# A change to a kernel

A Trainium2 kernel in Tile. Each change is traced through the code before it is run; then its result is given, and at the end why.

## The inputs

From the reference program:

~~~python
kernel_name = 'mk_prb_d2_jaxref_r4_85ad11'
~~~

The reference program's inputs, by name, type and shape:

~~~text
L0_attn_encodings: float32 [8, 1024, 256]
L0_attn_attn_W: float32 [256, 768]
L0_attn_attn_b: float32 [768]
L0_attn_out_W: float32 [256, 256]
L0_attn_out_b: float32 [256]
L0_ffn_router_w: float32 [256, 8]
L0_ffn_router_b: float32 [8]
L0_ffn_expert_w: float32 [8, 256, 256]
L0_ffn_expert_b: float32 [8, 256]
L1_attn_W1: float32 [512, 256]
L1_attn_b1: float32 [512]
L1_attn_W2: float32 [256, 512]
L1_attn_b2: float32 [256]
L1_attn_Wq: float32 [256, 256]
L1_attn_Wk: float32 [256, 256]
L1_attn_Wv: float32 [256, 256]
L1_attn_Wo: float32 [256, 256]
L1_ffn_W_exp: float32 [256, 1024]
L1_ffn_b_exp: float32 [1024]
L1_ffn_up_weights: float32 [10, 512, 2, 2]
L1_ffn_up_bias: float32 [1024]
L1_ffn_down_weights: float32 [10, 512, 2, 2]
L1_ffn_W_con: float32 [1024, 256]
L1_ffn_b_con: float32 [256]
L1_ffn_down_bias: float32 [256]
~~~

## The kernel

This version passes the check below. Parts that the changes do not touch are left out, as marked.

~~~python
import itertools
from collections import deque
from contextlib import ExitStack
import concourse.bass as bass
import concourse.tile as tile
from concourse import mybir
from concourse._compat import with_exitstack
F32 = mybir.dt.float32
F32R = mybir.dt.float32r
BF16 = mybir.dt.bfloat16
I32 = mybir.dt.int32
AF = mybir.ActivationFunctionType
# ... lines 13 to 16 left out
NB = 8
NTOK = 1024
D = 256
P = 128
NT = NTOK // P
NTT = NB * NT
NH = 16
NE = 8
NX = NTT + NE - 1
DH = 1024
NST = 10
LN_EPS = 1e-5
EPS = 1e-6
MASKED = -10000.0
# ... lines 31 to 51 stand in the diff
@with_exitstack
def two_layers(ctx: ExitStack, tc: tile.TileContext, a: dict, out: bass.AP):
    nc = tc.nc
    PE, DVE, ACT, POOL, SP = nc.tensor, nc.vector, nc.scalar, nc.gpsimd, nc.sync
    const = ctx.enter_context(tc.tile_pool(name="const", bufs=1, reuse_waits="tile"))
    small = ctx.enter_context(tc.tile_pool(name="small", bufs=2, reuse_waits="tile"))
    dram = ctx.enter_context(tc.tile_pool(name="dram", bufs=1, space=DRAM))
    def load(pool, name, shape, src):
        t = pool.tile(shape, F32, tag=name, name=name)
        SP.dma_start(t, src)
# ... lines 62 to 70 stand in the diff
    iota = cst[:, C_IOTA : C_IOTA + NX]
    identb = const.tile([P, P], BF16, tag="identb", name="identb")
    DVE.tensor_copy(identb, ident)
    negmask = const.tile([P, 512], F32, tag="negmask", name="negmask")
    POOL.memset(negmask[:, : 512 - P], 0.0)
    POOL.tensor_copy(negmask[:, 512 - P :], cst[:, C_NEG : C_NEG + P])
    ones = const.tile([P, P], F32, tag="ones", name="ones")
    POOL.memset(ones, 1.0)
# ... lines 79 to 82 left out
    masked = const.tile([P, 1], F32, tag="masked", name="masked")
    POOL.memset(masked, MASKED)
    bexp = const.tile([P, 8], F32, tag="bexp", name="bexp")
    gate_all = const.tile([P, NTT], F32, tag="gate_all", name="gate_all")
    place = const.tile([P, NTT], I32, tag="place", name="place")
    where = const.tile([P, NX], I32, tag="where", name="where")
    stack0 = [const.tile([P, 4, NTOK], BF16, tag=f"{k}0", name=f"{k}0") for k in "qk"]
    psum = ctx.enter_context(tc.tile_pool(name="psum", bufs=1, space=PSUM))
    roles, turns = {}, {}
    def assign(**to):
        for role, banks in to.items():
            roles[role], turns[role] = banks, itertools.cycle(banks)
    def bank(name, role="ms", shape=(P, 512), dt=F32):
        return psum.tile(list(shape), dt, tag=f"bank{next(turns[role])}", name=name)
    def any_bank(name):
        return bank(name, "any")
    def wide():
        assign(mx=(0, 1, 2), sc=(3, 4, 5), av=(6,), ms=(7,), any=(0, 3, 7, 4, 1, 6, 5, 2))
# ... lines 101 to 108 stand in the diff
    y2_d = spill("y2", [P, NT, D])
    sorted_d = dram.tile([NX * P, D], F32, tag="sorted", name="sorted")
    mixed_d = dram.tile([NX * P, D], F32, tag="mixed", name="mixed")
    ew_d = dram.tile([NE * P, 4 * D], F32, tag="ew", name="ew")
    we_d = dram.tile([P, 2, 2 * DH], F32, tag="we", name="we")
    wc_d = dram.tile([2, DH, D], F32, tag="wc", name="wc")
    def split(src, hi, lo):
        ACT.copy(hi, src)
        DVE.tensor_tensor(lo, src, hi.bitcast(F32), ALU.subtract)
    def pair(pool, shape, tag, name, bufs=None):
        kw = {} if bufs is None else {"bufs": bufs}
        return tuple(
            pool.tile(shape, F32R, tag=tag + s, name=name + s, **kw) for s in ("_h", "_l")
        )
    def weight(pool, stage, name, shape, src):
        if stage is None:
            with tc.tile_pool(name=f"st_{name}", bufs=2, reuse_waits="tile") as p:
                stage = lambda n, name: p.tile([P, n], F32, tag="stage", name=name)
                return weight(pool, stage, name, shape, src)
        hi, lo = pair(pool, shape, name, name)
        for i, s in enumerate(src):
# ... lines 130 to 136 left out
    def stacked(pool, name, rows, k):
# ... lines 138 to 141 left out
        to = 0
# ... lines 143 to 163 left out
    def products(ps, terms, first=None):
# ... lines 165 to 186 left out
    def transposing(src, dst, n):
        for c in range(2):
# ... lines 189 to 191 left out
            split(ps, dst[0][:, c], dst[1][:, c])
# ... lines 193 to 209 left out
    def residue(pool, prt, src, bias, n):
        r = pool.tile([P, 512], F32, tag="res", name=f"res_{n}")
        if bias is None:
            DVE.tensor_tensor(r, src, prt[:, 0], ALU.subtract)
        else:
            DVE.scalar_tensor_tensor(r, src, bias, prt[:, 0], ALU.add, ALU.subtract)
        ACT.copy(prt[:, 1], r)
# ... lines 217 to 224 stand in the diff
        swaps = []
        for s in range(7):
            swap = pool.tile([P, P], F32, tag=f"swap{s}", name=f"swap{s}")
            to = swap.rearrange("p (b e r) -> p b e r", e=2, r=1 << s)
            of = ident.rearrange("p (b e r) -> p b e r", e=2, r=1 << s)
            for i in range(2):
                POOL.tensor_copy(to[:, :, i, :], of[:, :, 1 - i, :])
            swaps.append(swap)
        yield
        def scaled(w, by, n):
            t = small.tile([P, D + 1], F32, tag="bft", name=f"bft_{n}")
            t = t[:, : w.shape[1]]
            ACT.activation(t, w, AF.Copy, scale=by)
            return t
        def within(own, other, stages, n):
            m = None
            for s in stages:
                new = pool.tile([P, 8, P], F32, tag="bfm", name=f"bfm{n}{s}", bufs=2)
                for c in range(0, 8, 4):
                    if m is not None:
                        ps = any_bank(f"bf_{n}_{s}_{c}")
                        PE.matmul(ps, swaps[s], m[:, c : c + 4], start=True, stop=True)
                    for i in range(4):
                        k = c + i
                        one = ident if m is None else m[:, k]
# ... lines 250 to 302 left out
        for c in range(8):
            ps = any_bank(f"bfd_{c}")[:, :D]
            PE.matmul(ps, m[:, c], w[:, c], start=True, stop=True)
            hi, lo = pair(pool, [P, 512], "we", f"wc_{c}", bufs=2)
            split(ps, hi[:, :D], lo[:, :D])
            for k, v in enumerate((hi, lo)):
                SP.dma_start(wc_d[k, c * P : (c + 1) * P], v[:, :D].bitcast(F32))
            yield
    def prepare0(done):
        with ExitStack() as es:
            wp = es.enter_context(tc.tile_pool(name="w0", bufs=1, side="right", reuse_waits="tile"))
            work = es.enter_context(tc.tile_pool(name="wk0", bufs=2, side="right", reuse_waits="tile"))
            def load_x(b, h):
                t = work.tile([P, 4, D], F32, tag="x", name=f"x_{b}_{h}")
                SP.dma_start(
# ... lines 318 to 321 left out
            xs = [load_x(*halves[0])]
            rows = lambda n: [a[n][c * P : (c + 1) * P] for c in range(2)]
            stage = lambda n, name: work.tile([P, n], F32, tag="res", name=name)
            wvr = weight(wp, stage, "wvr0", [P, 2, D + NE], rows("wvr0"))
            bvr = two_rows(wp, "bvr0", [a["bvr0"]])
            bqk = load(wp, "bqk0", [P, 4], a["bqk0"])
            wqk = weight(wp, stage, "wqk0", [P, 2, 512], rows("wqk0"))
# ... lines 329 to 341 stand in the diff
            hot_all = wp.tile([P, NTT, NE], F32, tag="hot_all", name="hot_all")
            def choose(b, logits):
                n = f"a{b}"
                shape = [P, NT, NE]
                top = small.tile([P, NT], F32, tag="top", name=f"top_{n}")
                gates = small.tile(shape, F32, tag="gates", name=f"gates_{n}")
                gate = gate_all[:, b * NT : (b + 1) * NT]
                hot = hot_all[:, b * NT : (b + 1) * NT]
                DVE.tensor_reduce(top, logits, AX.X, ALU.max)
                top_b = top.unsqueeze(2).to_broadcast(shape)
                DVE.tensor_tensor(hot, logits, top_b, ALU.is_equal)
                DVE.tensor_tensor(logits, logits, top_b, ALU.subtract)
                ACT.activation(logits, logits, AF.Exp)
                DVE.tensor_reduce(gate, logits, AX.X, ALU.add)
                DVE.reciprocal(gate, gate)
                DVE.tensor_tensor(hot, hot, desc.unsqueeze(1).to_broadcast(shape), ALU.mult)
                DVE.tensor_reduce(top, hot, AX.X, ALU.max)
                DVE.tensor_tensor(hot, hot, top.unsqueeze(2).to_broadcast(shape), ALU.is_equal)
                DVE.tensor_tensor(gates, hot, gate.unsqueeze(2).to_broadcast(shape), ALU.mult)
                gh = small.tile(shape, F32R, tag="gh", name=f"gh_{n}")
                DVE.tensor_copy(gh, gates)
                for r in (0, 2):
                    POOL.tensor_copy(gates9[:, :, r, :NE], gh.bitcast(F32))
                DVE.tensor_tensor(gates9[:, :, 1, :NE], gates, gh.bitcast(F32), ALU.subtract)
                return SP.dma_start(gates_d[b], gates9.rearrange("p t r e -> p t (r e)"))
            def norm(i):
                b, h = halves[i]
                x = xs[i]
                layernorm(x, x, f"a{b}_{h}")
                SP.dma_start(
                    xn_d[b][h * 512 : (h + 1) * 512].rearrange("(t p) d -> p t d", p=P), x
                )
                xT = pair(work, [P, 2, 512], "xT", f"xT_a{b}_{h}")
                for _ in transposing(x, xT, f"a{b}_{h}"):
                    pass
                return xT
            xT_next = norm(0)
            yield
            for i, (b, h) in enumerate(halves):
                n = f"a{b}_{h}"
# ... lines 382 to 417 stand in the diff
                    cols = slice(h * 512, (h + 1) * 512)
                    for j in range(2):
                        ps = any_bank(f"qk_{n}_{c}_{j}")
                        project(ps, wqk, j * D + c * P, xT, 0)
                        bias = bqk[:, 2 * j + c : 2 * j + c + 1]
                        prt = work.tile([P, 3, 512], BF16, tag="parts", name=f"prt_{n}_{c}_{j}", bufs=3)
                        ACT.activation(prt[:, 0], ps, AF.Identity, bias=bias)
                        residue(work, prt, ps, bias, f"{n}_{c}_{j}")
                        put(parts_d[0][b][j, c][:, :, cols], prt)
                        yield
                    if c == 0 and i + 1 < len(halves):
                        xT_next = norm(i + 1)
                        yield
                if h == 0:
                    last = choose(b, logits)
                    done.append(b)
                    first = b * NX // NB
                    m = (b + 1) * NX // NB - first
                    with tc.issue_after(last.ins):
                        SP.dma_start(
                            sorted_d[first * P : (first + m) * P].rearrange("(k p) d -> p k d", p=P),
                            zeros.to_broadcast([P, m, D]),
                        )
                    yield
            shape = [P, NTT, NE]
            tile8 = lambda name, bufs=None: small.tile(
# ... lines 444 to 450 stand in the diff
            onesb = wp.tile([P, P], BF16, tag="onesb", name="onesb")
            POOL.memset(onesb, 1.0)
            before, total = any_bank("before"), any_bank("total")
            PE.matmul(before, tru, hotb, start=True, stop=True)
            PE.matmul(total, onesb, hotb, start=True, stop=True)
            at, tot = (work.tile(shape, F32, tag="res", name=n) for n in ("at", "tot"))
            ACT.copy(flat(at), before)
            ACT.copy(flat(tot), total)
# ... lines 459 to 462 left out
            while s < NTT:
                new = work.tile(shape, F32, tag="x", name=f"inc_{s}")
                POOL.tensor_copy(new[:, :s], inc[:, :s])
                DVE.tensor_tensor(new[:, s:], inc[:, s:], inc[:, : NTT - s], ALU.add)
                inc = new
                s *= 2
            cnt = small.tile([P, NE], F32, tag="cnt", name="cnt")
            DVE.tensor_scalar(cnt, inc[:, NTT - 1], 1.0 / P, None, ALU.mult)
            there = work.tile([P, NE, NX], F32, tag="parts", name="there", bufs=3)
            shape_x = [P, NE, NX]
            DVE.tensor_tensor(
                there, cnt.unsqueeze(2).to_broadcast(shape_x),
                iota.unsqueeze(1).to_broadcast(shape_x), ALU.is_gt,
            )
            tiles = small.tile([P, NE], F32, tag="tiles", name="tiles")
# ... lines 478 to 486 left out
            start = small.tile([P, NE], F32, tag="start", name="start")
            DVE.tensor_tensor(start, end, tiles, ALU.subtract)
            DVE.tensor_scalar(start, start, float(P), None, ALU.mult)
            DVE.tensor_tensor(at, at, inc, ALU.add)
            DVE.tensor_tensor(at, at, start.unsqueeze(1).to_broadcast(shape), ALU.add)
            DVE.tensor_tensor(at, at, hot_all, ALU.mult)
            pos = small.tile([P, NTT], F32, tag="pos", name="pos")
            DVE.tensor_reduce(pos, at, AX.X, ALU.add)
            DVE.tensor_copy(place, pos)
            DVE.tensor_tensor(
                there, iota.unsqueeze(1).to_broadcast(shape_x),
                end.unsqueeze(2).to_broadcast(shape_x), ALU.is_ge,
            )
            row = small.tile([P, NX], F32, tag="row", name="row")
            DVE.tensor_reduce(row, there.rearrange("p e x -> p x e"), AX.X, ALU.add)
            DVE.tensor_scalar(row, row, float(NE - 1), float(P), ALU.min, ALU.mult)
            DVE.tensor_tensor(row, row, part.to_broadcast([P, NX]), ALU.add)
            DVE.tensor_copy(where, row)
            yield
    def attention(layer, finish_with, ready=lambda b: None):
        causal = layer == 0
        n = "ab"[layer]
        per = 38 if causal else 64
# ... lines 510 to 516 stand in the diff
        def load_stack(u):
            b, g = units[u]
            ready(b)
            c, gg = g // 2, g % 2
            for i in range(2):
                src = parts_d[layer][b][i, c].rearrange("s (d j) f -> (s d) j f", j=8)
                src = src[:, 4 * gg : 4 * gg + 4, :]
                to = 0
                for s0, s1 in SLOTS[i]:
                    m = 16 * (s1 - s0)
                    SP.dma_start(sets[u % NSET][i][to : to + m], src[16 * s0 : 16 * s1])
                    to += m
        def max_step(u, t, k, w, heads):
            q, kk = sets[u % NSET]
            sc = bank(f"mx_{n}_{u}_{t}_{k}_{heads[0]}", "mx")
            diag = causal and k * 512 + w == (t + 1) * P
            for i, j in enumerate(heads):
                PE.matmul(
# ... lines 535 to 538 left out
            for i, j in enumerate(heads):
                top = mms[u][:, t, j, k : k + 1]
                s = sc[:, i * w : (i + 1) * w]
                if diag:
                    junk = small.tile([P, 512], BF16, tag="mxj", name=f"mxj_{n}_{u}_{t}_{k}_{j}")
                    DVE.tensor_tensor_reduce(
                        junk[:, :w], s, negmask[:, 512 - w :], 1.0, -3.0e38, ALU.add, ALU.max, top
                    )
                else:
                    DVE.tensor_reduce(top, s, AX.X, ALU.max)
        def put_max(u):
            mm = mms.pop(u)
            nm = small.tile([P, 4, NT], F32, tag="nm", name=f"nm_{n}_{u}")
            if causal:
                mx = small.tile([P, NT, 4], F32, tag="mxs", name=f"mxs_{n}_{u}")
# ... lines 554 to 563 stand in the diff
            r = small.tile([P, 4, NT], F32, tag="nmr", name=f"nmr_{n}_{u}")
            POOL.tensor_copy(prt[:, 0], nm)
# ... lines 566 to 575 stand in the diff
                    rows[32 * i : 32 * i + 32],
                )
        def max_stream():
            for u in range(len(units)):
                mm = small.tile([P, NT, 4, 2], F32, tag="mm", name=f"mm_{n}_{u}")
                mms[u] = mm
                if causal:
                    POOL.memset(mm[:, 0:4, :, 1], -3.0e38)
                steps = []
                for t in range(NT):
                    top = (t + 1) * P if causal else NTOK
                    for k in range(2):
                        w = min(512, top - k * 512)
                        if w > 0:
                            steps += [(t, k, w, heads) for heads in together(w)]
# ... lines 591 to 597 left out
        steps = itertools.count()
        early = (next(steps) for _ in ahead)
        yield early
        with ExitStack() as es:
            wp = es.enter_context(tc.tile_pool(name=f"wa{n}", bufs=1, reuse_waits="tile"))
            work = es.enter_context(tc.tile_pool(name=f"wka{n}", bufs=2, reuse_waits="tile"))
            for i in range(1, NSET):
                sets.append([
                    wp.tile([P, 4, NTOK], BF16, tag=f"{k}{i}", name=f"{k}{i}{n}") for k in "qk"
                ])
# ... lines 608 to 631 stand in the diff
                sc = bank(f"sc_{n}_{u}_{h}_{kt}_{heads[0]}", "sc")
                for i, j in enumerate(heads):
                    PE.matmul(
                        sc[:, i * w : (i + 1) * w], kk[0:99, j, kt * P : (kt + 1) * P],
                        q[0:99, j, h * 512 + c0 : (h + 1) * 512], start=True, stop=True,
                    )
                p = work.tile([P, 512], F32, tag="p", name=f"p_{n}_{u}_{h}_{kt}_{heads[0]}", bufs=11)
                ACT.activation(p[:, : m * w], sc[:, : m * w], AF.Exp, scale=0.25)
                if causal and kt >= 4 * h:
                    to = p[:, : m * w].rearrange("p (i f) -> p i f", i=m)[:, :, :P]
                    POOL.affine_select(
                        to, to, [[0, m], [1, P]], ALU.is_ge, 0.0, base=0, channel_multiplier=-1,
                    )
# ... lines 645 to 702 stand in the diff
            for i in early:
                if due(i):
                    next(extra, None)
                if i == per + LEAD[layer]:
                    break
            pending = deque()
            now = 0
            for u in range(len(units)):
                b, g = units[u]
                if u + NSET - 1 < len(units):
                    load_stack(u + NSET - 1)
                if u + 1 < len(units):
                    load_values(u + 1)
                for h in range(2):
                    last = 4 * h + 3 if causal else NT - 1
                    cell = {}
                    for kt in range(last + 1):
                        c0 = max(0, kt * P - h * 512) if causal else 0
                        ps4 = []
                        for heads in together(512 - c0):
# ... lines 723 to 732 stand in the diff
                        def block(u=u, h=h, kt=kt, last=last, ps4=ps4, c0=c0, cell=cell):
                            if kt == 0:
# ... lines 735 to 741 stand in the diff
            for _, f in pending:
                f()
            for g in (*later_work, extra):
                for _ in g:
                    pass
    def finish0(wp, work, before):
        ready = []
        def load_half(b, h):
            x = work.tile([P, 4, D], F32, tag="x", name=f"xa_{b}_{h}", bufs=1)
            SP.dma_start(x, a["x"][b, h * 512 : (h + 1) * 512].rearrange("(t p) d -> p t d", p=P))
            g = work.tile([P, 4, 3 * (NE + 1)], F32, tag="gates", name=f"gates_{b}_{h}")
            SP.dma_start(g, gates_d[b][:, 4 * h : 4 * h + 4])
            return x, g
        def finish(b, h, oT, loaded):
            outw, b9 = ready
            x, g = loaded
            gT = work.tile([27, 512], F32R, tag="gT", name=f"gT_{b}_{h}", bufs=1)
            ps = bank(f"gt_{b}_{h}")
            for i in range(4):
                PE.transpose(ps[:27, i * P : (i + 1) * P], g[:, i], ident)
            DVE.tensor_copy(gT, ps[:27, :])
            yield
            for i in range(4):
                ps = bank(f"y_{b}_{h}_{i}")
                products(ps[:, :D], by_token(oT, outw, i), (gT[:, i * P : (i + 1) * P], b9))
                DVE.tensor_tensor(x[:, i, :], ps[:, :D], x[:, i, :], ALU.add)
                yield
            SP.dma_start(x1_d[b][:, 4 * h : 4 * h + 4], x)
        def behind():
            yield from itertools.islice(before, 24)
            rows = [a["outw"][c * P : (c + 1) * P] for c in range(2)]
# ... lines 773 to 776 left out
            with ExitStack() as es:
                pool = es.enter_context(tc.tile_pool(name="wx", bufs=1, side="right", reuse_waits="tile"))
# ... lines 779 to 785 left out
            es = ExitStack()
            w1 = es.enter_context(tc.tile_pool(name="w1", bufs=1, side="right", reuse_waits="tile"))
# ... lines 788 to 853 left out
    def weights1(wp):
        rows = lambda n, k: [a[n][c * P : (c + 1) * P] for c in range(k)]
# ... lines 856 to 860 left out
        with tc.tile_pool(name="st1", bufs=2, reuse_waits="tile") as p:
            stage = lambda n, name: p.tile([P, n], F32, tag="stage", name=name)
            w1t = weight(wp, stage, "w1t", [P, 2, 512], rows("w1t", 2))
            w2t = weight(wp, stage, "w2t", [P, 4, D], rows("w2t", 4))
            wqk = weight(wp, stage, "wqk1", [P, 2, 512], rows("wqk1", 2))
            wv = weight(wp, stage, "wv1", [P, 2, D], rows("wv1", 2))
        def load_x(b):
            x = wp.tile([P, NT, D], F32, tag="x", name=f"x1_{b}", bufs=2)
            SP.dma_start(x, x1_d[b])
            for t in range(NT):
                y = wp.tile([P, D], F32, tag="y", name=f"y_{b}_{t}", bufs=3)
# ... lines 872 to 874 left out
                DVE.scalar_tensor_tensor(x[:, t], y, gate, x[:, t], ALU.mult, ALU.add)
            return x
        def norm(b, x):
            xn = []
            for h in range(2):
                t = wp.tile([P, 4, D], F32, tag="xn", name=f"xn_b{b}_{h}", bufs=2)
                layernorm(x[:, 4 * h : 4 * h + 4], t, f"b{b}_{h}")
                xn.append(t)
            return xn
        x = load_x(0)
        return b1, b2, bcs, w1t, w2t, wqk, wv, load_x, norm, x, norm(0, x)
    def before1(weights, following):
        b1, b2, bcs, w1t, w2t, wqk, wv, load_x, norm, x_next, xn_next = weights
# ... lines 888 to 894 stand in the diff
            wc = pair(wp, [P, 8, D], "wc", "wc")
            for k in range(2):
                POOL.dma_start(we[k].rearrange("p c f -> p (c f)"), we_d[:, k])
                POOL.dma_start(wc[k], wc_d[k].rearrange("(c p) f -> p c f", p=P))
            def hidden(name, ps, func, bias):
                f = work.tile([P, 512], F32, tag="f", name=f"f_{name}", bufs=2)
                ins = ACT.activation(f, ps, func, bias=bias)
                hl = pair(work, [P, 512], "hl", f"hl_{name}", bufs=4)
# ... lines 903 to 905 left out
            def features(b, h, xn):
                xT = pair(work, [P, 2, 512], "xT", f"xT_b{b}_{h}", bufs=3)
                return xT, transposing(xn[h], xT, f"b{b}_{h}")
            def distance(b, xn):
                n = f"b{b}"
                tile8 = lambda name: small.tile([P, NT], F32, tag=name, name=f"{name}_{n}")
# ... lines 912 to 917 left out
                DVE.tensor_scalar(zz, z, -1.0, None, ALU.add)
# ... lines 919 to 938 left out
            def metric(b, h, xT):
                n = f"b{b}_{h}"
                acc = [bank(f"g_{n}_{c}", "acc") for c in range(2)]
                for k in range(4):
                    ps = bank(f"h1_{n}_{k}", "up")
                    project(ps, w1t, k * P, xT, 0)
                    (hh, hl), _ = hidden(f"h{n}_{k}", ps, AF.Tanh, b1[:, k : k + 1])
                    for c in range(2):
                        wcols = slice(c * P, (c + 1) * P)
                        wh, wl = (w[:, k, wcols] for w in w2t)
                        for i, (l, r) in enumerate(((wh, hh), (wh, hl), (wl, hh))):
                            PE.matmul(
# ... lines 951 to 954 left out
                for c in range(2):
                    g = work.tile([P, 512], F32, tag="gm", name=f"gm_{n}_{c}", bufs=4)
                    last = ACT.activation(g, acc[c], AF.Tanh, bias=b2[:, c : c + 1])
                    DVE.tensor_scalar(g, g, 0.1, eta[:, c : c + 1], ALU.mult, ALU.add)
                    gm.append(g)
                return gm, last
            def projections(b, h, xn, gm):
                n = f"b{b}_{h}"
                vT = pair(work, [P, 2, 512], "vT", f"vT_{n}", bufs=1)
                yield from transposing(xn[h], vT, f"v{n}")
                for i in range(4):
                    t = 4 * h + i
# ... lines 967 to 974 stand in the diff
                    for j in (1, 0):
                        ps = any_bank(f"qk_{n}_{c}_{j}")
                        project(ps, wqk, j * D + c * P, vT, 0)
                        prt = work.tile(
                            [P, 3, 512], BF16, tag="parts", name=f"prt_{n}_{c}_{j}", bufs=PARTS
                        )
                        if j == 0:
                            DVE.tensor_tensor(gm[c], ps, gm[c], ALU.mult)
                            ps = gm[c]
                        ACT.copy(prt[:, 0], ps)
                        residue(work, prt, ps, None, f"{n}_{c}_{j}")
                        put(parts_d[1][b][j, c][:, :, cols], prt)
                        yield
            def butterfly(b, h, xT, x):
                n = f"b{b}_{h}"
                acc = [bank(f"w_{n}_{i}", "acc") for i in range(2)]
                for i in range(2):
                    PE.matmul(acc[i], *bcs, start=True, stop=False)
                for k in range(8):
                    ps = bank(f"f_{n}_{k}", "up")
                    project(ps, we, k * P, xT, 0)
                    (fh, fl), _ = hidden(f"f{n}_{k}", ps, AF.Gelu, bexp[:, k : k + 1])
                    for i in range(4):
                        cols = slice(i * P, (i + 1) * P)
                        to = acc[i // 2][:, i % 2 * D : i % 2 * D + D]
# ... lines 1000 to 1060 left out
    def finish1(wp, work):
        wo = weight(wp, None, "wo1", [P, 2, D], [a["wo1"][c * P : (c + 1) * P] for c in range(2)])
        def load_half(b, h):
            x = work.tile([P, 4, D], F32, tag="x", name=f"y2_{b}_{h}")
            SP.dma_start(x, y2_d[b][:, 4 * h : 4 * h + 4])
            return x
        def finish(b, h, oT, x):
            o = work.tile([P, 4, D], F32, tag="o", name=f"o_{b}_{h}", bufs=1)
            for i in range(4):
                ps = bank(f"o_{b}_{h}_{i}", "out")
                products(ps[:, :D], by_token(oT, wo, i))
                ACT.activation(o[:, i, :], ps[:, :D], AF.Copy, scale=0.1)
                yield
            ss = small.tile([P, 4], F32, tag="ss4", name=f"ss_o{b}_{h}")
            squares(o, ss, f"o{b}_{h}")
            o0 = lifted(ss, f"o{b}_{h}")
            yield
            DVE.tensor_copy(o[:, :, 0], o0)
            POOL.tensor_tensor(x, x, o, ALU.add)
            SP.dma_start(
                out[b, h * 512 : (h + 1) * 512, :].rearrange("(t p) d -> p t d", p=P), x
            )
        return finish, load_half, iter(())
# ... lines 1084 to 1087 left out
    def ready(b):
        while len(done) <= b:
            next(prepare)
    ready(0)
    assign(**R0)
    first = attention(0, lambda wp, work: finish0(wp, work, prepare), ready)
    second = attention(1, finish1)
    for _ in first:
        pass
    assign(**RF)
    before1(weights[1], second)
    weights[0].close()
    assign(**R1)
    for _ in second:
        pass
def _constants(np):
    c = np.zeros((P, C_END), np.float32)
    p = np.arange(P)
# ... lines 1106 to 1116 stand in the diff
    c[:, C_P] = p
    c[:, C_IOTA:] = np.arange(NX)
    return c
def _layout(np, i):
    f = lambda name: np.asarray(i[name])
    def by_dim(w):
        v = w.reshape(*w.shape[:-1], 2, 8, 16)
        return np.swapaxes(v, -1, -2).reshape(w.shape)
    def columns(v):
        return np.moveaxis(v.reshape(*v.shape[:-1], -1, P), -1, 0)
    def pairs(w):
        own, fwd, bwd = (np.zeros((NST, DH), np.float32) for _ in range(3))
        for s in range(NST):
            v = w[s].reshape(-1, 1 << s, 2, 2)
            to = lambda p, q: np.stack([p, q], axis=1).reshape(DH)
            own[s] = to(v[:, :, 0, 0], v[:, :, 1, 1])
            fwd[s] = to(v[:, :, 0, 1], v[:, :, 1, 0])
            bwd[s] = to(v[:, :, 1, 0], v[:, :, 0, 1])
        return own, fwd, bwd
    w = f("L0_attn_attn_W").reshape(D, NH, 48)
    bq = f("L0_attn_attn_b").reshape(NH, 48)
# ... lines 1138 to 1183 left out
~~~

## The check

Each version is built for the chip and then run in the instruction-level simulator with its race detector on. The run must end, and the outputs must be finite and agree with the reference within bounds. A version can fail by a data race, a semaphore race, a deadlock, NaN or inf, wrong values, a read of memory that it has not written, or a refusal by the build. The simulator fills memory that was never written with NaN and refuses most reads of bytes that still belong to an earlier tile. Tile gives a tile its slot at its first write; tiles of one tag take their slots in the order in which the code first writes them, while other ready work may be reordered; a deadlock over slots is found when the kernel is built.

## Change 1, to the kernel above

~~~diff
--- before.py
+++ after.py
@@ -31,21 +31,21 @@
 NSET = 3
 LEAD = (22, 28)
 SLOTS = (((0, 3), (0, 2), (0, 1)), ((0, 1), (0, 1), (0, 1), (1, 2), (1, 2), (2, 3)))
-ON = (1, 2)
-UT = (0, 1)
 R0 = dict(mx=(0, 1, 2), sc=(3, 4), av=(5,), ms=(6, 7), any=(6, 7), put=(6, 7), out=(6, 7))
 RF = dict(acc=(0, 1, 2), up=(3, 4), any=(5, 6, 7))
 RL = dict(any=(5, 6), mx=(7,), put=(7,))
 EARLY = (1, 2)
 GO = 64
 PARTS = 3
+IDLE = 1
+WAIT = (4, 4)
 FOLD = (8, 300, 2)
 SIDE = (1, 1, 1, 1, 2, 2, 2, 2, 2, 2, 2, 2, 2, 2, 2, 2)
 R1 = dict(mx=(0, 1, 2), sc=(3, 4, 5), av=(6, 7), put=(3, 4, 5), out=(3, 4, 5))
 PACE = (0.5, 0.25)
 LAG = 2
 C_ID, C_NEG, C_TRI, C_TRU, C_CLAMP, C_CNT, C_DESC, C_ETA, C_P, C_IOTA, C_END = (
-    0, 128, 256, 384, 512, 520, 528, 536, 538, 539, 539 + NX,
+    0, 128, 256, 385, 513, 521, 649, 657, 659, 660, 660 + NX,
 )
 def chunks(src):
     return src.rearrange("(c p) f -> p c f", p=P)
@@ -62,9 +62,9 @@
         return t
     cst = load(const, "cst", [P, C_END], a["consts"])
     ident = cst[:, C_ID : C_ID + P]
-    tri = cst[:, C_TRI : C_TRI + P]
+    tri = cst[:, C_TRI : C_TRI + P + 1]
     clamp = cst[:, C_CLAMP : C_CLAMP + NT]
-    count = cst[:, C_CNT : C_CNT + NT]
+    count = cst[:32, C_CNT : C_CNT + P]
     desc = cst[:, C_DESC : C_DESC + NE]
     eta = cst[:, C_ETA : C_ETA + 2]
     part = cst[:, C_P : C_P + 1]
@@ -101,8 +101,11 @@
     def spill(name, shape, dt=F32):
         return [dram.tile(shape, dt, tag=f"{name}{b}", name=f"{name}{b}") for b in range(NB)]
     parts_d = [spill(f"parts{i}_", [2, 2, 3, P, NTOK], BF16) for i in range(2)]
-    vals_d = [spill(f"vals{i}_", [P, NT, 8, 48]) for i in range(2)]
-    later_d = spill("later", [P, NT, D])
+    vals_d = [spill(f"vals{i}_", [P, NT, NH, 32]) for i in range(2)]
+    later_d = spill("later", [2, P, NTOK])
+    weight_d = spill("weight", [2, NH, NT, P])
+    sums_d = [[spill(f"sums{i}{h}_", [NH, 32, 512]) for h in range(2)] for i in range(2)]
+    scale_d = [[spill(f"scale{i}{h}_", [2, NH, 512]) for h in range(2)] for i in range(2)]
     gates_d = spill("gates", [P, NT, 3 * (NE + 1)])
     xn_d = spill("xn", [NTOK, D])
     x1_d = spill("x1", [P, NT, D])
@@ -217,8 +220,8 @@
         POOL.tensor_tensor(prt[:, 2], r, prt[:, 1], ALU.subtract)
     def put(dst, prt):
         SP.dma_start(dst.rearrange("s p f -> p s f"), prt)
-    def put_values(vals, t, ps):
-        ACT.copy(vals[:, t, :, 0:3:2, :], ps[:, :D].rearrange("p (q e d) -> p q e d", e=2, d=16))
+    def put_values(vals, ps):
+        ACT.copy(vals[:, :, 0, :], ps[:, :D].rearrange("p (j d) -> p j d", d=16))
     def fold(pool):
         coef = load(pool, "coef", [P, 6, NST, 8], a["coef"])
         upb = load(pool, "upb", [P, 8], a["upb"])
@@ -329,13 +332,10 @@
             xs.append(load_x(*halves[1]))
             zeros = wp.tile([P, 1, D], F32, tag="zeros", name="zeros")
             POOL.memset(zeros, 0.0)
-            vals = [wp.tile([P, 8, 3, 16], F32, tag=f"v{i}", name=f"v0_{i}") for i in range(4)]
+            vals = [wp.tile([P, NH, 2, 16], F32, tag=f"v{i}", name=f"v0_{i}") for i in range(3)]
             for v in vals:
                 POOL.memset(v[:, :, 1, :], 1.0)
-            rows = [wp.tile([1, 8, 3, 16], F32, tag=f"r{i}", name=f"r0_{i}") for i in range(3)]
-            for r in rows:
-                POOL.memset(r[:, :, 1, :], 1.0)
-            turn = itertools.cycle(vals), itertools.cycle(rows)
+            turn = itertools.cycle(vals)
             gates9 = wp.tile([P, NT, 3, NE + 1], F32, tag="gates9", name="gates9")
             POOL.memset(gates9[:, :, :, NE : NE + 1], 0.0)
             POOL.memset(gates9[:, :, 0:3:2, NE : NE + 1], 1.0)
@@ -382,36 +382,32 @@
                 xT = xT_next
                 if h:
                     logits = small.tile([P, NT, NE], F32, tag="lg", name=f"lg_{n}")
-                    prev = None
+                    after = None
+                late = work.tile([P, 2, 4, P + 1], F32, tag="later", name=f"later_{n}", bufs=1)
                 for k in range(3, -1, -1):
                     t = 4 * h + k
                     ps = any_bank(f"v_{n}_{t}")
                     products(ps[:, : D + NE], by_token(xT, wvr, k), bvr)
-                    v, row = (next(i) for i in turn)
-                    put_values(v.unsqueeze(1), 0, ps)
+                    v = next(turn)
+                    put_values(v, ps)
+                    plain = work.tile([P, D], F32, tag="plain", name=f"plain_{n}_{t}")
+                    ACT.copy(plain, ps[:, :D])
                     ACT.copy(logits[:, t, :], ps[:, D : D + NE])
-                    own = v[:, :, 0:3:2, :]
-                    put_values(row.unsqueeze(1), 0, ps[0:1])
-                    for r0, r1, src in ((1, P, v), (0, 1, row)):
-                        SP.dma_start(
-                            vals_d[0][b][r0:r1, t], src[r0:r1].rearrange("p q e d -> p q (e d)")
-                        )
-                    if prev is None:
-                        POOL.memset(own[0:1], 0.0)
-                    else:
-                        late, above = prev
-                        POOL.tensor_tensor(
-                            own[0:1], late[0:1].rearrange("p (q e d) -> p q e d", e=2, d=16),
-                            above[:, :, 0:3:2, :], ALU.add,
-                        )
+                    SP.dma_start(vals_d[0][b][:, t], v.rearrange("p j e d -> p j (e d)"))
                     yield
                     ps = any_bank(f"later_{n}_{t}")
-                    PE.matmul(ps[:, :D], tri, own, start=True, stop=True)
-                    late = work.tile([P, D], F32, tag="later", name=f"later_{n}_{t}", bufs=3)
-                    ACT.copy(late, ps[:, :D])
-                    SP.dma_start(later_d[b][:, t], late)
-                    prev = late, row
+                    for c in range(2):
+                        to = ps[:, c * (P + 1) : (c + 1) * (P + 1)]
+                        PE.matmul(to, plain[:, c * P : (c + 1) * P], tri, start=True, stop=True)
+                        if after is None:
+                            ACT.copy(late[:, c, k], to)
+                        else:
+                            ACT.activation(late[:, c, k], to, AF.Identity, bias=after[:, c])
+                    after = late[:, :, k, P : P + 1]
                     yield
+                for c in range(2):
+                    to = later_d[b][c][:, h * 512 : (h + 1) * 512]
+                    SP.dma_start(to.rearrange("p (k q) -> p k q", q=P), late[:, c, :, :P])
                 if i + 2 < len(halves):
                     xs.append(load_x(*halves[i + 2]))
                 for c in range(2):
@@ -444,7 +440,7 @@
                 shape, F32, tag=name[:3], name=name, **({"bufs": bufs} if bufs else {})
             )
             flat = lambda t: t.rearrange("p t e -> p (t e)")
-            hotb = work.tile([P, NTT * NE], BF16, tag="later", name="hotb", bufs=3)
+            hotb = work.tile([P, NTT * NE], BF16, tag="hotb", name="hotb", bufs=1)
             DVE.tensor_copy(hotb, flat(hot_all))
             tru = wp.tile([P, P], BF16, tag="tru", name="tru")
             POOL.tensor_copy(tru, cst[:, C_TRU : C_TRU + P])
@@ -510,7 +506,7 @@
         due = lambda i: int((i + 1) * PACE[layer]) > int(i * PACE[layer])
         units = [(b, g) for b in range(NB) for g in range(4)]
         sets = [stack0]
-        mms, es_ = {}, {}
+        mms = {}
         def together(w):
             m = 512 // w
             return [range(j, j + m) for j in range(0, 4, m)]
@@ -554,10 +550,6 @@
                 DVE.tensor_reduce(mx, mm, AX.X, ALU.max)
                 DVE.tensor_tensor(mx, mx, clamp.unsqueeze(2).to_broadcast([P, NT, 4]), ALU.max)
                 POOL.tensor_scalar(nm, mx.rearrange("p t j -> p j t"), -1.0, None, ALU.mult)
-                e = small.tile([P, NT, 4], F32, tag="e", name=f"e_{n}_{u}", bufs=3)
-                ACT.activation(e, mx, AF.Exp, bias=masked, scale=-0.25)
-                POOL.tensor_scalar(e, e, 1.0, None, ALU.min)
-                es_[u] = e
             else:
                 DVE.tensor_reduce(nm.rearrange("p j t -> p t j"), mm, AX.X, ALU.max, negate=True)
             prt = small.tile([P, 3, 4, NT], BF16, tag="nmp", name=f"nmp_{n}_{u}")
@@ -566,10 +558,23 @@
             POOL.tensor_tensor(r, nm, prt[:, 0], ALU.subtract)
             POOL.tensor_copy(prt[:, 1], r)
             POOL.tensor_tensor(prt[:, 2], r, prt[:, 1], ALU.subtract)
-            ps = bank(f"nmt_{n}_{u}", "put", (96, P), BF16)
-            PE.transpose(ps, prt.rearrange("p r j t -> p (r j t)"), identb)
+            ps = bank(f"nmt_{n}_{u}", "put")
+            psb = ps[:96, : P // 2].bitcast(BF16)
+            PE.transpose(psb, prt.rearrange("p r j t -> p (r j t)"), identb)
             rows = small.tile([96, P], BF16, tag="nmrow", name=f"nmrow_{n}_{u}")
-            DVE.tensor_copy(rows, ps)
+            if causal:
+                psf = ps[:32, P : 2 * P]
+                PE.transpose(psf, nm.rearrange("p j t -> p (j t)"), ident)
+                e = small.tile([32, 2, P], F32, tag="e", name=f"e_{n}_{u}")
+                ACT.activation(e[:, 0], psf, AF.Exp, bias=masked[:32], scale=0.25)
+                POOL.tensor_scalar(e[:, 0], e[:, 0], 1.0, None, ALU.min)
+                POOL.tensor_tensor(e[:, 1], e[:, 0], count, ALU.mult)
+                b, g = units[u]
+                for i in range(2):
+                    SP.dma_start(
+                        weight_d[b][i, 4 * g : 4 * g + 4].rearrange("j t f -> (j t) f"), e[:, i]
+                    )
+            DVE.tensor_copy(rows, psb)
             for i in range(3):
                 SP.dma_start(
                     sets[u % NSET][0][96 + i : 97 + i].rearrange("o j (t f) -> o (j t) f", f=P),
@@ -608,24 +613,12 @@
                 SP.dma_start(sets[i][1][96:99], stack0[1][96:99])
             finish, load_half, extra = finish_with(wp, work)
             later_work = deque()
-            values, on = {}, {}
+            values = {}
             def load_values(u):
                 b, g = units[u]
-                v = work.tile([P, NT, 2, 3, 16], F32, tag="vals", name=f"vals_{n}{u}", bufs=3)
-                SP.dma_start(
-                    v.rearrange("p t q e d -> p t q (e d)"),
-                    vals_d[layer][b][:, :, 2 * g : 2 * g + 2],
-                )
-                lt = None
-                if causal:
-                    lt = work.tile([P, NT, 64], F32, tag="later", name=f"later_{n}{u}")
-                    SP.dma_start(lt, later_d[b][:, :, 64 * g : 64 * g + 64])
-                values[u] = v, lt
-                if g == 0:
-                    on[b] = [
-                        work.tile([P, 4, D], F32, tag=f"on{h}", name=f"on_{n}{b}_{h}", bufs=ON[layer])
-                        for h in range(2)
-                    ]
+                v = work.tile([P, NT, 4, 32], F32, tag="vals", name=f"vals_{n}{u}", bufs=3)
+                SP.dma_start(v, vals_d[layer][b][:, :, 4 * g : 4 * g + 4])
+                values[u] = v
             def exp_step(u, h, kt, c0, heads):
                 q, kk = sets[u % NSET]
                 w, m = 512 - c0, len(heads)
@@ -645,58 +638,56 @@
                 return [p[:, i * w : (i + 1) * w] for i in range(m)]
             def weigh(u, av, kt, last, ps4, c0):
                 for i in range(4):
-                    v = values[u][0][:, kt, i // 2, i % 2 : i % 2 + 2, :]
                     PE.matmul(
-                        av[32 * i : 32 * i + 32, c0:], v.rearrange("p e d -> p (e d)"), ps4[i],
+                        av[32 * i : 32 * i + 32, c0:], values[u][:, kt, i], ps4[i],
                         start=(kt == 0), stop=(kt == last),
                     )
-            def norm(u, h, av):
+            def put_sums(u, h, av):
                 b, g = units[u]
-                dst = on[b][h][:, :, 64 * g : 64 * g + 64]
-                dst = dst.rearrange("p t (q e d) -> p t q e d", e=2, d=16)
-                uu = work.tile([P, 512], F32, tag="u", name=f"u_{n}_{u}_{h}", bufs=1)
-                ACT.copy(uu, av)
-                ps = av if UT[layer] else bank(f"ut_{n}_{u}_{h}")
-                for i in range(4):
-                    PE.transpose(ps[:, i * P : (i + 1) * P], uu[:, i * P : (i + 1) * P], ident)
-                psv = ps.rearrange("p (t q e d) -> p t q e d", t=4, e=4, d=16)
-                num, den = psv[:, :, :, 0:4:3, :], psv[:, :, :, 1:3, 0]
-                rc = small.tile([P, 4, 2, 2], F32, tag="rc", name=f"rc_{n}_{u}_{h}")
-                mult = DVE.tensor_tensor
+                t = work.tile([P, 512], F32, tag="u", name=f"u_{n}_{u}_{h}")
+                ACT.copy(t, av)
+                dst = sums_d[layer][h][b][4 * g : 4 * g + 4]
+                SP.dma_start(dst.rearrange("j r f -> (j r) f"), t)
+            def outputs(b, h):
+                more = load_half(b, h)
+                m = f"{n}_{b}_{h}"
+                oT = pair(work, [P, 2, 512], "oT", f"oT_{m}", bufs=1)
+                sums, scales = sums_d[layer][h][b], scale_d[layer][h][b]
+                folded = lambda s: s.rearrange("j (w f) -> j w f", f=64)
+                def compact(name, src):
+                    t = small.tile([P, 64], F32, tag=name, name=f"{name}_{m}")
+                    SP.dma_start(t, folded(src))
+                    return t
+                den = compact("den", sums[:, 16])
+                inv = small.tile([P, 64], F32, tag="inv", name=f"inv_{m}")
                 if causal:
-                    eh = es_[u][:, 4 * h : 4 * h + 4, :]
-                    es = work.tile([P, 4, 4, 16], F32, tag="es", name=f"es_{n}_{u}_{h}")
-                    lv = values[u][1][:, 4 * h : 4 * h + 4, :]
-                    POOL.tensor_tensor(
-                        es, lv.rearrange("p t (h d) -> p t h d", d=16),
-                        eh.unsqueeze(3).to_broadcast([P, 4, 4, 16]), ALU.mult,
-                    )
-                    ec = small.tile([P, 4, 4], F32, tag="ec", name=f"ec_{n}_{u}_{h}")
-                    POOL.tensor_tensor(
-                        ec, eh, count[:, 4 * h : 4 * h + 4].unsqueeze(2).to_broadcast([P, 4, 4]),
-                        ALU.mult,
-                    )
-                    es = es.rearrange("p t (q e) d -> p t q e d", e=2)
-                    DVE.tensor_tensor(es, num, es, ALU.add)
-                    num = es
-                    DVE.tensor_tensor(rc, den, ec.rearrange("p t (q e) -> p t q e", e=2), ALU.add)
-                    den = rc
-                    mult = POOL.tensor_tensor
-                DVE.reciprocal(rc, den)
-                mult(dst, num, rc.unsqueeze(4).to_broadcast([P, 4, 2, 2, 16]), ALU.mult)
-            def outputs(b, h):
-                x = load_half(b, h)
-                oT = pair(work, [P, 2, 512], "oT", f"oT_{n}_{b}_{h}", bufs=1)
+                    common = weight_d[b][:, :, 4 * h : 4 * h + 4].rearrange("i j t f -> i j (t f)")
+                    e, ec = compact("we", common[0]), compact("wc", common[1])
+                    POOL.tensor_tensor(den, den, ec, ALU.add)
+                DVE.reciprocal(inv, den)
+                SP.dma_start(folded(scales[0]), inv)
+                if causal:
+                    POOL.tensor_tensor(e, e, inv, ALU.mult)
+                    SP.dma_start(folded(scales[1]), e)
+                yield
+                def operand(name, c, src):
+                    t = work.tile([P, 512], F32, tag=name, name=f"{name}_{m}_{c}", bufs=1 if causal else 2)
+                    SP.dma_start(t, src)
+                    return t
                 for c in range(2):
-                    ps = bank(f"ot_{n}_{b}_{h}_{c}", "out")
-                    for i in range(4):
-                        PE.transpose(
-                            ps[:, i * P : (i + 1) * P],
-                            on[b][h][:, i, c * P : (c + 1) * P], ident,
-                        )
-                    split(ps, oT[0][:, c, :], oT[1][:, c, :])
+                    heads = slice(8 * c, 8 * c + 8)
+                    each = lambda i: scales[i, heads].unsqueeze(1).to_broadcast([8, 16, 512])
+                    v = operand("num", c, sums[heads, :16])
+                    POOL.tensor_tensor(v, v, operand("scale", c, each(0)), ALU.mult)
+                    if causal:
+                        late = operand("late", c, later_d[b][c][:, h * 512 : (h + 1) * 512])
+                        POOL.tensor_tensor(late, late, operand("share", c, each(1)), ALU.mult)
+                        POOL.tensor_tensor(v, v, late, ALU.add)
+                    split(v, oT[0][:, c, :], oT[1][:, c, :])
                     yield
-                yield from finish(b, h, oT, x)
+                for _ in range(WAIT[layer]):
+                    yield IDLE
+                yield from finish(b, h, oT, more)
             for u in range(1, NSET - 1):
                 load_stack(u)
             load_values(0)
@@ -723,10 +714,12 @@
                             ps4 += exp_step(u, h, kt, c0, heads)
                             next(early, None)
                             now += 1
+                            idle = True
                             if later_work:
-                                if next(later_work[0], 1):
+                                idle = next(later_work[0], later_work)
+                                if idle is later_work:
                                     later_work.popleft()
-                            elif due(now):
+                            if idle and due(now):
                                 next(extra, None)
                             while pending and pending[0][0] <= now:
                                 pending.popleft()[1]()
@@ -735,7 +728,7 @@
                                 cell["av"] = bank(f"av_{n}_{u}_{h}", "av")
                             weigh(u, cell["av"], kt, last, ps4, c0)
                             if kt == last:
-                                norm(u, h, cell["av"])
+                                put_sums(u, h, cell["av"])
                                 if units[u][1] == 3:
                                     later_work.append(outputs(units[u][0], h))
                         pending.append((now + LAG, block))
@@ -888,7 +881,7 @@
         with ExitStack() as es:
             wp = es.enter_context(tc.tile_pool(name="w1f", bufs=1, reuse_waits="tile"))
             work = es.enter_context(tc.tile_pool(name="wk1", bufs=2, reuse_waits="tile"))
-            vals = [wp.tile([P, 8, 3, 16], F32, tag=f"v{i}", name=f"v1_{i}") for i in range(2)]
+            vals = [wp.tile([P, NH, 2, 16], F32, tag=f"v{i}", name=f"v1_{i}") for i in range(2)]
             for v in vals:
                 POOL.memset(v[:, :, 1, :], 1.0)
             we = pair(wp, [P, 2, DH], "we", "we")
@@ -967,8 +960,8 @@
                     ps = any_bank(f"v_{n}_{i}")
                     products(ps[:, :D], by_token(vT, wv, i))
                     v = vals[i % 2]
-                    put_values(v.unsqueeze(1), 0, ps)
-                    SP.dma_start(vals_d[1][b][:, t], v.rearrange("p q e d -> p q (e d)"))
+                    put_values(v, ps)
+                    SP.dma_start(vals_d[1][b][:, t], v.rearrange("p j e d -> p j (e d)"))
                     yield
                 cols = slice(h * 512, (h + 1) * 512)
                 for c in range(2):
@@ -1106,11 +1099,11 @@
     c[:, C_ID : C_ID + P] = np.eye(P)
     c[:, C_NEG : C_NEG + P] = np.where(p[None, :] > p[:, None], -1e30, 0.0)
     c[:, C_TRI : C_TRI + P] = p[:, None] > p[None, :]
-    c[0, C_TRI : C_TRI + P] = 1.0
+    c[:, C_TRI + P] = 1.0
     c[:, C_TRU : C_TRU + P] = p[:, None] < p[None, :]
     masked = NTOK - 1 - (np.arange(NT)[None, :] * P + p[:, None])
     c[:, C_CLAMP : C_CLAMP + NT] = np.where(masked > 0, 4.0 * MASKED, -3e38)
-    c[:, C_CNT : C_CNT + NT] = masked
+    c[:, C_CNT : C_CNT + P] = NTOK - 1 - (p[:, None] % NT * P + p[None, :])
     c[:, C_DESC : C_DESC + NE] = np.arange(NE, 0, -1)
     c[:, C_ETA : C_ETA + 2] = 1.0
     c[0, C_ETA] = -1.0
~~~

### Trace

1. The hunks, in order.
- Constants: `ON` and `UT` go, `IDLE = 1` and `WAIT = (4, 4)` come; `C_TRI` spans 129 columns, `C_CNT` 128.
- `tri` becomes [128, 129], `count` becomes `cst[:32]` × 128.
- DRAM: `vals_d` [P, 8, 16, 32], `later_d` [2, P, 1024], new `weight_d`, `sums_d`, `scale_d`.
- `put_values` writes `vals[:, :, 0, :]`, 16 heads × 16.
- `prepare0` setup: three `vals` tiles [P, 16, 2, 16], `rows` removed.
- `prepare0` loop: one `late` tile [P, 2, 4, 129] per half, tag `later`, `bufs=1`; new tag `plain`; two matmuls into one `any` bank; `after` as ACT bias.
- `hotb` moves to its own tag.
- `es_` and the old `e` go.
- `put_max`: one `put` bank holds `psb` (bf16) and `psf` (fp32); new `e` [32, 2, 128] stored to `weight_d`.
- `load_values`: v [P, 8, 4, 32]; `on` and the `later` load go.
- `weigh` reindexed; `norm` becomes `put_sums`; `outputs` normalises through DRAM with tags `den`, `inv`, `we`, `wc`, `num`, `scale`, `late`, `share`.
- Loop pacing through `idle`; the call to `put_sums`.
- `before1`: `vals` shape, `put_values` call.
- `_constants`: a column of ones at `C_TRI + P`, new `C_CNT`.

2. Constant offsets. `C_TRI` 256 + 129 = 385 = `C_TRU`; + 128 = 513 = `C_CLAMP`; + 8 = 521 = `C_CNT`; + 128 = 649; + 8 = 657; + 2 = 659; + 1 = 660. `C_TRI + P` = 384 lies just below `C_TRU`. No overlap.

3. The `later` matmul. `PE.matmul(to, plain[:, c * P : (c + 1) * P], tri, ...)` gives out[f, q] = sum over p > q of plain[p, f], and column 128 the sum over all p. Columns used are 0..128 and 129..257, under 512. Does the second `start=True` spoil the first result? The Trainium skill, page "PSUM — Partial Sum Buffer", states that a first matmul clears the written-bits of the bank and not its data, and nothing accumulates here. Whether an fp32 output of 129 columns at byte 516 is refused, the Trainium skill does not say. `plain` is written by `ACT.copy(plain, ps[:, :D])` before the `yield` and the matmul.

4. `after` within one half. Trip k = 3 with `after is None`: `ACT.copy(late[:, c, 3], to)`, then `after = late[:, :, 3, 128:129]`. Trip k = 2 writes `late[:, c, 2]` with bias `late[:, c, 3, 128]`, added to all 129 columns, so column 128 carries the running total. Trips k = 1 and 0 repeat this. Read and write are disjoint bytes of one tile, both written before read, and Tile supplies the same-engine wait.

5. `after` across halves. The definition of `halves` is left out. The printed lines allocate `logits` under `if h:` and consume it under `if h == 0: last = choose(b, logits)`, so h = 1 precedes h = 0 for each b. `after = None` stands only under `if h:`. After (b = 0, h = 1), `after = late[:, :, 0, 128:129]` of tile `later_a0_1`. Trip (b = 0, h = 0) runs `late = work.tile([P, 2, 4, P + 1], F32, tag="later", ..., bufs=1)`, giving `later_a0_0`. Its first write, k = 3, c = 0, takes the `else` branch: `ACT.activation(late[:, c, k], to, AF.Identity, bias=after[:, c])`.

6. Can that instruction get a slot? It writes `later_a0_0`, which needs the single slot of tag `later`. The slot belongs to `later_a0_1` until all its accessors are done, and these include this activation (c = 0) and the next one (c = 1), through `bias`. The instruction waits for a release that waits for the instruction. The removed code carried `prev = late, row` over the same boundary with `bufs=3` and one tile per t, which left a free slot. `hotb`, the other printed user of the tag at `bufs=3`, has moved to tag `hotb`, so no printed line widens it. No reordering breaks the cycle: a deadlock over slots, on the second half of batch 0.

7. `put_max` bank. `psb = ps[:96, :64].bitcast(BF16)` covers bytes 0..255, [96, 128]; `psf = ps[:32, 128:256]` covers bytes 512..1023. The bf16 transpose has unit step and even length. ACT reads `psf` and DVE reads `psb` in quadrant 0 of one bank, a collision if they overlapped, reads included. Both are views of the one tile `ps`, and Tile serialises two engines on one bank within a tensor, which orders them. POOL touches only `e` and `count`, both SBUF from partition 0.

8. Values of `e`. `nm` = −mx, so `scale=0.25` equals the old `scale=-0.25` on `mx`. Rows are `(j t)`, row r has t = r % 8, and `C_CNT` holds 1023 − (r % 8 · 128 + f), the count of later tokens. Row 7, f = 127 gives 0. Units u = 4b..4b+3 write all 16 heads of `weight_d[b]` in `put_max`, ahead of `outputs(b, h)`, which is queued only at g = 3.

9. `vals`, `weigh`, `put_sums`. Slot e = 1 is memset to 1.0 once, slot 0 by `put_values`. `values[u][:, kt, i]` is [128, 32], so rows 32i..32i+15 of `av` are numerators and 32i+16.. denominators for every head. Groups sit in separate quadrants. `put_sums` stores them as `(j r)` to heads 4g..4g+3, and `sums[:, 16]` is a ones row. The removed `norm` took PE transposes and DVE reads of PSUM with it; `av` is now released by the single `ACT.copy(t, av)`.

10. `outputs`. `compact` moves [16, 8, 64] to 128 partitions × 64, the same folding for `den`, `we`, `wc` and the store of `inv`. `scales[0]` is stored before `each(0)` reads it, `scales[1]` only when causal, and `each(1)` is read only when causal. The broadcast repeats the source, which the Trainium skill, page "DMA: Bandwidth & Descriptors", allows. Partition 16j + d of chunk c is feature 128c + 16j + d, matching `later_d[b][c]` and the old transposed `on`. With `bufs=1`, `num`, `scale`, `late` and `share` of c = 0 are all consumed before c = 1 writes them: unlike step 6, no instruction reads the old tile while writing the new.

11. Pacing. A working step yields None and skips `extra`; `IDLE` lets it advance; an exhausted generator is popped, and an emptied deque reads false once. The tail loop drains `later_work` and `extra`, so only the order of issue shifts.

12. Space. `late` is 4128 B against 3072 B, `plain` adds 2048 B, `hotb` 1024 B, `vals` 6144 B against 6144 B, and `rows` frees 4608 B. In attention the new tags replace `on`, `later` and `es`. Growth is small and the total cannot be formed.

13. Weighing. The cycle of steps 5 and 6 holds on every schedule and arises while slots are allocated, before any simulation. A refusal of the 129-column matmul or of a reshaped DMA is possible but rests on no stated rule, and ranks below it. The forecast is that the build finds a slot deadlock on tag `later` at `later_a0_0`.

Verdict before the run: it deadlocks (chance of passing: 4 in 100).

### Result

The version deadlocked.

~~~text
DeadlockException: Deadlock detected!
Tile xa_0_1_4264 (needed by I-4265, InstDMACopy from kernel.py::744) is waiting for a slot of tag 'x' of pool 'wkaa' (bufs=1); all of that tag's slots are held by xa_0_0_3762.
Tile mm_a_2_1711 (needed by I-1712, InstMemset from kernel.py::588) is waiting for a slot of tag 'mm' of pool 'small' (bufs=2); all of that tag's slots are held by mm_a_0_721, mm_a_1_1137.
Tile x_2_1_889 (needed by I-890, InstDMACopy from kernel.py::320) is waiting for a slot of tag 'x' of pool 'wk0' (bufs=2); all of that tag's slots are held by x_1_0_578, x_1_1_411.
Tile later_a0_0_503 (needed by I-519, InstActivation from kernel.py::405) is waiting for a slot of tag 'later' of pool 'wk0' (bufs=1); all of that tag's slots are held by later_a0_1_336.
Tile plain_a0_0_1_549 (needed by I-550, InstTensorCopy from kernel.py::394) is waiting for a slot of tag 'plain' of pool 'wk0' (bufs=2); all of that tag's slots are held by plain_a0_0_2_531, plain_a0_0_3_513.
Tile qk_a0_0_0_1_594 (needed by I-595, InstMatmult from kernel.py::174) is waiting for a slot of tag 'bank3' of pool 'psum' (bufs=1); all of that tag's slots are held by later_a0_0_3_517.
Tile tp_a1_1_1_635 (needed by I-636, InstMatmult from kernel.py::194) is waiting for a slot of tag 'bank4' of pool 'psum' (bufs=1); all of that tag's slots are held by later_a0_0_2_535.
Tile qk_a0_0_1_0_642 (needed by I-643, InstMatmult from kernel.py::174) is waiting for a slot of tag 'bank1' of pool 'psum' (bufs=1); all of that tag's slots are held by v_a0_0_1_540.
Tile vals_a3_2824 (needed by I-2825, InstDMACopy from kernel.py::620) is waiting for a slot of tag 'vals' of pool 'wkaa' (bufs=3); all of that tag's slots are held by vals_a0_719, vals_a1_1445, vals_a2_2099.
If the tiles on a line above must be live at the same time, raise bufs= for their tag or give some of them another tag.
  line 1173, in kernel: with tile.TileContext(nc, schedule_with_timeline_sim=True) as tc:
~~~

## Trying a fix

Steps 5 and 6 found it: I-519, needing `later_a0_0_503`, waits for the one slot of tag `later`, held by `later_a0_1_336`, which its bias reads. Copying the two carried totals into `small` frees the big tile without a second 4128-byte slot.

~~~diff
--- before.py
+++ after.py
@@ -406,4 +406,8 @@
                     after = late[:, :, k, P : P + 1]
                     yield
+                if h:
+                    carry = small.tile([P, 2, 1], F32, tag="after", name=f"after_{n}")
+                    POOL.tensor_copy(carry, after)
+                    after = carry
                 for c in range(2):
                     to = later_d[b][c][:, h * 512 : (h + 1) * 512]
~~~

After half h = 1, the next half reads its bias from `carry`, so `later_a0_1` can be released once the copy and its two stores finish. Tag `after` has two slots and one writer per batch. It holds 8 bytes of data per partition in each slot, so space should scarcely move. The remaining risk is a second slot cycle, a race or a wrong value elsewhere in this large change, hidden until now by the build stopping here. Chance of passing: 82 in 100.

The patched version passed the check.

The run confirms that the carried copy removes the cycle in build and simulator, and shows no second fault; the patched version was not run on a chip. The patch cures the fault. It adds one small `POOL` copy per batch and keeps the merged tile. "the next half reads its bias from `carry`" holds for trip k = 3 alone; later trips read `late`. `bufs=2` on tag `later` was another place to mend, and was not tried.

## Why change 1 failed

The rule is the builder's, and its message states it: tiles live at the same time need more slots or another tag. A tile whose first write reads the previous tile of its tag is live together with it.

Before the change, the old `late` was read across halves by `POOL.tensor_tensor` into `own[0:1]`, ahead of the matmul. The new tile's first write, `ACT.copy(late, ps[:, :D])`, read only PSUM.

On a chip. The build stops while the instructions are being ordered, so no program exists and nothing reaches a chip.

The trace in hindsight. Steps 5 and 6 decided it. Step 5 inferred the order h = 1 before h = 0 without the left-out `halves`; the tile names in the message confirm it.

Step 7 is false as worded in "POOL touches only `e` and `count`": in `put_max` POOL also touches `mx`, `nm`, `r` and `prt`, all SBUF, so its finding stands. The offsets of step 2 and the byte counts of step 12 (4128, 3072, 2048, 1024, 6144, 4608) recount correctly.

The doubts of steps 3 and 13, the 129-column output at byte 516 and the reshaped DMAs, are settled for build and simulator, since the patched version keeps both; on a chip they are not run. Byte 516 is a multiple of the four bytes of an fp32 element, and the second output ends at byte 1032 of its 2 KiB bank, so neither the alignment rule nor the limit of one bank is broken.

To carry over. When a change merges per-trip tiles into one tile or lowers `bufs`, follow every loop-carried view such as `after` across the point where the tag is allocated again. Once every slot of the tag is held, the new tile's first write waits for every use of the tile whose slot it takes. Check that this write is not itself such a use, and that no such use has to wait for it.
